# Attention phase: the PSUM split between score banks and row-maximum banks, with score and exp semaphores counted per head

A Trainium2 kernel in raw Bass, reviewed for correctness before it was run.

## The reference

~~~python
import numpy as np
import jax
import jax.numpy as jnp
def _softmax(x, axis=-1):
    return jax.nn.softmax(x, axis=axis)
def _gelu(x):
    return jax.nn.gelu(x, approximate=True)
def _silu(x):
    return jax.nn.silu(x)
def _sigmoid(x):
    return jax.nn.sigmoid(x)
def _layernorm(x, axis=-1, eps=1e-05):
    m = jnp.mean(x, axis=axis, keepdims=True)
    v = jnp.var(x, axis=axis, keepdims=True)
    return (x - m) / jnp.sqrt(v + eps)
def _scatter_add(tgt, idx, src, axis=0):
    return tgt.at[idx].add(src)
def _segment_sum(src, seg, n):
    return jax.ops.segment_sum(src, seg, n)
kernel_name = 'mk_seq_preln_d1_jaxref_r4_bbcf32'
def setup_inputs(seed: int=0):
    np.random.seed(seed)
    _w = jnp.asarray
    def _L0_attn_setup():
        import jax, jax.numpy as jnp
        import numpy as np
        B, S, D_IN = (2, 512, 512)
        D_OUT, DL, H = (512, 128, 16)
        DH = D_OUT // H
        key = jax.random.key(seed)
        ks = jax.random.split(key, 20)
        g = lambda k, shp: jax.random.normal(k, shp, dtype=jnp.float32) * 0.02
        return {'x': jax.random.normal(ks[0], (B, S, D_IN), dtype=jnp.float32), 'wq_w': g(ks[1], (D_IN, D_OUT)), 'wq_b': g(ks[2], (D_OUT,)), 'wk_w': g(ks[3], (D_IN, D_OUT)), 'wk_b': g(ks[4], (D_OUT,)), 'wkl_w': g(ks[5], (D_OUT, DL)), 'wkl_b': g(ks[6], (DL,)), 'wv_w': g(ks[7], (D_IN, D_OUT)), 'wv_b': g(ks[8], (D_OUT,)), 'wvl_w': g(ks[9], (D_OUT, DL)), 'wvl_b': g(ks[10], (DL,)), 'upk_w': g(ks[11], (H, DL, DH)), 'upk_b': g(ks[12], (H, DH)), 'upv_w': g(ks[13], (H, DL, DH)), 'upv_b': g(ks[14], (H, DH)), 'wo_w': g(ks[15], (D_OUT, D_OUT)), 'wo_b': g(ks[16], (D_OUT,))}
    _L0_attn_in = _L0_attn_setup()
    def _L0_ffn_setup():
        import jax, jax.numpy as jnp
        import numpy as np
        NUM_EXPERTS = 8
        TOP_K = 2
        ROUTED_SCALE = 1.0
        D_MODEL = 512
        D_FFN = 352
        key = jax.random.key(seed)
        ks = jax.random.split(key, 8)
        s = 0.02
        return {'hidden_states': jax.random.normal(ks[0], (2, 256, D_MODEL), jnp.float32), 'gate_w': jax.random.normal(ks[1], (NUM_EXPERTS, D_MODEL), jnp.float32) * s, 'w_gate': jax.random.normal(ks[2], (NUM_EXPERTS, D_MODEL, D_FFN), jnp.float32) * s, 'w_up': jax.random.normal(ks[3], (NUM_EXPERTS, D_MODEL, D_FFN), jnp.float32) * s, 'w_down': jax.random.normal(ks[4], (NUM_EXPERTS, D_FFN, D_MODEL), jnp.float32) * s, 'sw_gate': jax.random.normal(ks[5], (D_MODEL, D_FFN), jnp.float32) * s, 'sw_up': jax.random.normal(ks[6], (D_MODEL, D_FFN), jnp.float32) * s, 'sw_down': jax.random.normal(ks[7], (D_FFN, D_MODEL), jnp.float32) * s}
    _L0_ffn_in = _L0_ffn_setup()
    _d = {'L0_attn_x': _L0_attn_in['x'], 'L0_attn_wq_w': _L0_attn_in['wq_w'], 'L0_attn_wq_b': _L0_attn_in['wq_b'], 'L0_attn_wk_w': _L0_attn_in['wk_w'], 'L0_attn_wk_b': _L0_attn_in['wk_b'], 'L0_attn_wkl_w': _L0_attn_in['wkl_w'], 'L0_attn_wkl_b': _L0_attn_in['wkl_b'], 'L0_attn_wv_w': _L0_attn_in['wv_w'], 'L0_attn_wv_b': _L0_attn_in['wv_b'], 'L0_attn_wvl_w': _L0_attn_in['wvl_w'], 'L0_attn_wvl_b': _L0_attn_in['wvl_b'], 'L0_attn_upk_w': _L0_attn_in['upk_w'], 'L0_attn_upk_b': _L0_attn_in['upk_b'], 'L0_attn_upv_w': _L0_attn_in['upv_w'], 'L0_attn_upv_b': _L0_attn_in['upv_b'], 'L0_attn_wo_w': _L0_attn_in['wo_w'], 'L0_attn_wo_b': _L0_attn_in['wo_b'], 'L0_ffn_gate_w': _L0_ffn_in['gate_w'], 'L0_ffn_w_gate': _L0_ffn_in['w_gate'], 'L0_ffn_w_up': _L0_ffn_in['w_up'], 'L0_ffn_w_down': _L0_ffn_in['w_down'], 'L0_ffn_sw_gate': _L0_ffn_in['sw_gate'], 'L0_ffn_sw_up': _L0_ffn_in['sw_up'], 'L0_ffn_sw_down': _L0_ffn_in['sw_down']}
    _x0 = _d['L0_attn_x']
    _d['L0_attn_x'] = jax.random.normal(jax.random.fold_in(jax.random.key(seed), 1), (2, 2048, 512), dtype=_x0.dtype)
    del _x0
    return _d
def reference(L0_attn_x, L0_attn_wq_w, L0_attn_wq_b, L0_attn_wk_w, L0_attn_wk_b, L0_attn_wkl_w, L0_attn_wkl_b, L0_attn_wv_w, L0_attn_wv_b, L0_attn_wvl_w, L0_attn_wvl_b, L0_attn_upk_w, L0_attn_upk_b, L0_attn_upv_w, L0_attn_upv_b, L0_attn_wo_w, L0_attn_wo_b, L0_ffn_gate_w, L0_ffn_w_gate, L0_ffn_w_up, L0_ffn_w_down, L0_ffn_sw_gate, L0_ffn_sw_up, L0_ffn_sw_down):
    def _L0_attn_ref(x, wq_w, wq_b, wk_w, wk_b, wkl_w, wkl_b, wv_w, wv_b, wvl_w, wvl_b, upk_w, upk_b, upv_w, upv_b, wo_w, wo_b):
        import jax, jax.numpy as jnp
        import numpy as np
        B, S, D_IN = (2, 512, 512)
        D_OUT, DL, H = (512, 128, 16)
        DH = D_OUT // H
        b, s, _ = x.shape
        k_lat = (x @ wk_w + wk_b) @ wkl_w + wkl_b
        v_lat = (x @ wv_w + wv_b) @ wvl_w + wvl_b
        q = (x @ wq_w + wq_b).reshape(b, s, H, DH).transpose(0, 2, 1, 3)
        k = jnp.einsum('bsl,hld->bhsd', k_lat, upk_w) + upk_b[None, :, None, :]
        v = jnp.einsum('bsl,hld->bhsd', v_lat, upv_w) + upv_b[None, :, None, :]
        scores = jnp.einsum('bhqd,bhkd->bhqk', q, k) / jnp.sqrt(jnp.float32(DH))
        causal = jnp.tril(jnp.ones((s, s), dtype=bool))
        scores = jnp.where(causal[None, None], scores, -jnp.inf)
        attn = jax.nn.softmax(scores, axis=-1)
        out = jnp.einsum('bhqk,bhkd->bhqd', attn, v)
        out = out.transpose(0, 2, 1, 3).reshape(b, s, D_OUT)
        return out @ wo_w + wo_b
    def _L0_ffn_ref(hidden_states, gate_w, w_gate, w_up, w_down, sw_gate, sw_up, sw_down):
        import jax, jax.numpy as jnp
        import numpy as np
        NUM_EXPERTS = 8
        TOP_K = 2
        ROUTED_SCALE = 1.0
        D_MODEL = 512
        D_FFN = 352
        B, S, D = hidden_states.shape
        x = hidden_states.reshape(-1, D)
        T = x.shape[0]
        logits = jnp.einsum('td,ed->te', x.astype(jnp.float32), gate_w)
        probs = jax.nn.softmax(logits, axis=-1)
        topk_w, topk_ids = jax.lax.top_k(probs, TOP_K)
        topk_w = topk_w / jnp.sum(topk_w, axis=-1, keepdims=True)
        gates = jnp.zeros((T, NUM_EXPERTS), jnp.float32).at[jnp.arange(T)[:, None], topk_ids].add(topk_w)
        gates = gates.astype(x.dtype)
        g = jnp.einsum('td,edf->etf', x, w_gate)
        u = jnp.einsum('td,edf->etf', x, w_up)
        h = jax.nn.silu(g) * u
        down = jnp.einsum('etf,efd->etd', h, w_down)
        routed = jnp.einsum('te,etd->td', gates, down)
        routed = routed * ROUTED_SCALE
        shared = jax.nn.silu(x @ sw_gate) * (x @ sw_up) @ sw_down
        out = routed + shared
        return out.reshape(B, S, D)
    x = L0_attn_x
    x = x + _L0_attn_ref(_layernorm(x, axis=-1), L0_attn_wq_w, L0_attn_wq_b, L0_attn_wk_w, L0_attn_wk_b, L0_attn_wkl_w, L0_attn_wkl_b, L0_attn_wv_w, L0_attn_wv_b, L0_attn_wvl_w, L0_attn_wvl_b, L0_attn_upk_w, L0_attn_upk_b, L0_attn_upv_w, L0_attn_upv_b, L0_attn_wo_w, L0_attn_wo_b)
    x = x + _L0_ffn_ref(_layernorm(x, axis=-1), L0_ffn_gate_w, L0_ffn_w_gate, L0_ffn_w_up, L0_ffn_w_down, L0_ffn_sw_gate, L0_ffn_sw_up, L0_ffn_sw_down)
    return x
_drawn_inputs = setup_inputs
def setup_inputs(seed=0):
    import zlib
    import numpy as np
    out = dict(_drawn_inputs(seed))
    spreads = {}
    factors = {'L0_attn_wq_w': 8.0,
     'L0_attn_wq_b': 8.0,
     'L0_attn_wk_w': 8.0,
     'L0_attn_wk_b': 200.0,
     'L0_attn_wkl_w': 8.0,
     'L0_attn_wkl_b': 200.0,
     'L0_attn_wv_w': 8.0,
     'L0_attn_wv_b': 8.0,
     'L0_attn_wvl_w': 8.0,
     'L0_attn_wvl_b': 30.317,
     'L0_attn_upk_w': 8.0,
     'L0_attn_upk_b': 200.0,
     'L0_attn_upv_w': 8.0,
     'L0_attn_upv_b': 48.72,
     'L0_attn_wo_w': 5.837,
     'L0_attn_wo_b': 81.669,
     'L0_ffn_gate_w': 8.0,
     'L0_ffn_w_gate': 8.0,
     'L0_ffn_w_up': 8.0,
     'L0_ffn_w_down': 8.0,
     'L0_ffn_sw_gate': 8.0,
     'L0_ffn_sw_up': 8.0,
     'L0_ffn_sw_down': 8.0}
    for name, (base, spread) in spreads.items():
        noise = np.random.default_rng([zlib.crc32(name.encode()), seed]).standard_normal(out[name].shape)
        drawn = base * np.exp(spread * noise) if base else spread * noise
        out[name] = jnp.asarray(drawn.astype(out[name].dtype))
    for name, factor in factors.items():
        out[name] = (out[name] * factor).astype(out[name].dtype)
    return out
~~~

## The kernel before

This version passed the check below.

Parts that the change does not touch are left out, as marked.

~~~python
from contextlib import ExitStack
import concourse.bass as bass
from concourse import mybir
F32 = mybir.dt.float32
F32R = mybir.dt.float32r
I32 = mybir.dt.int32
U32 = mybir.dt.uint32
ALU = mybir.AluOpType
ACT = mybir.ActivationFunctionType
AX = mybir.AxisListType
P = 128
BATCH, SEQ, D = 2, 2048, 512
T = BATCH * SEQ
H, DH, DL = 16, 32, 128
KD = D // P
CH = 512
NCH = T // CH
CPB = SEQ // CH
TPC = CH // P
EPS = 1e-5
E = 8
F = 352
FS = [(0, P), (P, P), (2 * P, F - 2 * P)]
NF = len(FS)
NT = T // P
class Alloc:
    def __init__(self, nc, ctx):
        self.nc, self.ctx = nc, ctx
    def sb(self, name, shape, dt=F32):
        return self.ctx.enter_context(self.nc.sbuf_tensor(name, shape, dt))
    def bank(self, name, cols=512, dt=F32):
        return self.ctx.enter_context(self.nc.psum_tensor(name, [P, cols], dt))
    def sem(self, name):
        return self.ctx.enter_context(self.nc.semaphore(name))
# ... lines 35 to 50 left out
def phase_project(nc, x, w, scratch):
    with ExitStack() as ctx:
# ... lines 53 to 74 left out
        vo = al.sb("a_vo", [P, TPC, D])
        tb = [al.bank(f"a_tb{n}") for n in range(KD)]
        ob = [al.bank(f"a_ob{n}") for n in range(4)]
        s_kv = al.sem("a_wk_wv_in")
        s_w = al.sem("a_weights_in")
# ... lines 80 to 98 left out
        s_out = al.sem("a_bank_read")
        s_st = al.sem("a_stored")
        s_free = al.sem("a_stage_free")
        NP = 2 + KD + KD + TPC
        Q0, K0, V0 = 2, 2 + KD, 2 + 2 * KD
        with nc.Block() as block:
            @block.sync
            def _(sp):
                with nc.allow_non_contiguous_dma(reason="bias columns"):
                    for n, name in ((1, "wk_w"), (2, "wv_w"), (0, "wq_w")):
                        sp.dma_start(wstage[:, n], w[name].rearrange("(k p) n -> p k n", p=P)).then_inc(s_kv if n else s_w, 16)
                    for n, name in enumerate(("wkl_w", "wvl_w")):
                        sp.dma_start(lat[:, n], w[name].rearrange("(k p) n -> p k n", p=P)).then_inc(s_w, 16)
# ... lines 112 to 120 left out
                def store(c):
                    rows = "(k p) t -> p k t"
                    sp.wait_ge(s_out, c * NP + K0)
                    sp.dma_start(scratch["qh"][c].rearrange(rows, p=P), f32(qh[:])).then_inc(s_st, 16)
                    sp.dma_start(scratch["ql"][c].rearrange(rows, p=P), f32(ql[:])).then_inc(s_st, 16)
                    sp.wait_ge(s_out, c * NP + V0)
                    sp.dma_start(scratch["kh"][c].rearrange(rows, p=P), f32(kh[:])).then_inc(s_st, 16)
                    sp.dma_start(scratch["kl"][c].rearrange(rows, p=P), f32(kl[:])).then_inc(s_st, 16)
                    sp.wait_ge(s_out, c * NP + NP)
                    sp.dma_start(scratch["v"][c].rearrange("(t p) n -> p t n", p=P), vo[:]).then_inc(s_st, 16)
                    sp.wait_ge(s_st, c * 80 + 80)
                    sp.nop().then_inc(s_free, 1)
                with sp.Fori(0, NCH) as c:
# ... lines 134 to 150 left out
            def _(act):
# ... lines 152 to 167 left out
                def high(c, js, first=False):
                    for j in js:
                        if j == Q0 and not first:
                            act.wait_ge(s_free, c)
                        act.wait_ge(s_mm, c * NP + j + 1)
                        dst, bias = (
                            (lh[:, j], bcol[:, 4, 2 + j:3 + j]) if j < Q0 else
                            (qh[:, j - Q0], bcol[:, 0, j - Q0:j - Q0 + 1]) if j < K0 else
                            (kh[:, j - K0], bcol[:, 3, j - K0:j - K0 + 1]))
                        act.activation(dst, ob[j % 4][:], ACT.Identity, bias=bias).then_inc(s_hi, 1)
# ... lines 178 to 188 left out
            def _(v):
# ... lines 190 to 208 left out
                def low(c, js):
                    for j in js:
                        if j < V0:
                            v.wait_ge(s_hi, c * V0 + j + 1)
                            dst, hi, bias = (
                                (ll[:, j], lh[:, j], bcol[:, 4, 2 + j:3 + j]) if j < Q0 else
                                (ql[:, j - Q0], qh[:, j - Q0], bcol[:, 0, j - Q0:j - Q0 + 1]) if j < K0 else
                                (kl[:, j - K0], kh[:, j - K0], bcol[:, 3, j - K0:j - K0 + 1]))
                            ins = v.scalar_tensor_tensor(out=dst, in0=ob[j % 4][:], scalar=bias, in1=f32(hi), op0=ALU.add, op1=ALU.subtract)
                        else:
                            v.wait_ge(s_mm, c * NP + j + 1)
                            ins = v.tensor_tensor(vo[:, j - V0], ob[j % 4][:], vb[:], ALU.add)
# ... lines 221 to 240 left out
            def _(pe):
# ... lines 242 to 271 left out
                def products(c, js, first=False):
                    for j in js:
                        if not (first and j < 4):
                            pe.wait_ge(s_out, c * NP + (j - 3 if j >= 4 else -((NP - 1 - j) % 4)))
                        bank = ob[j % 4][:]
                        if j < K0:
                            if j == 0:
                                pe.wait_ge(s_xl, c * KD + KD)
                            for k in range(KD):
                                wh, wl = ((fh[:, j, k], fl[:, j, k]) if j < Q0 else
                                          (wqh[:, k, (j - Q0) * P:(j - Q0 + 1) * P], wql[:, k, (j - Q0) * P:(j - Q0 + 1) * P]))
                                ins = mm3(nc, bank, wh, wl, xh[:, k], xl[:, k], k == 0, k == KD - 1)
                        elif j < V0:
                            m = j - K0
                            ins = mm3(nc, bank, uh[:, 0, m * P:(m + 1) * P], ul[:, 0, m * P:(m + 1) * P], lh[:, 0], ll[:, 0], True, True)
                        else:
                            t = j - V0
                            ins = mm3(nc, bank, lh[:, 1, t * P:(t + 1) * P], ll[:, 1, t * P:(t + 1) * P], uh[:, 1], ul[:, 1], True, True)
                        ins.then_inc(s_mm, 1)
                pe.wait_ge(s_split, 5)
# ... lines 292 to 300 left out
GPB = H // 4
NG = BATCH * GPB
HG = 4
PAIRS = 2
NQ = SEQ // CH
SCALE = 1.0 / DH ** 0.5
POOL_TILES = ((), (0, 1, 2, 4, 5), (0, 1, 2, 4, 5, 7, 8), (0, 1, 2, 4, 5, 7, 8, 10, 11, 12))
FINISH = (2, 4, 4, 2)
KRING = 6
# ... lines 310 to 317 left out
def key_chunk_before(it, j):
    before = NQ * it + j - KRING
    return divmod(before, NQ) if before >= 0 else None
def attention_plan(units, steps, first_step):
    stream, pending, turn_at = [], None, {}
# ... lines 323 to 353 left out
    for u, (it, q) in enumerate(units):
        at = 0
        if it:
            at = first_step[u - NQ + 1] + 5
            kb = key_chunk_before(it, q)
            if kb is not None:
                at = max(at, first_step[NQ * kb[0] + NQ - 1] + 2 * TPC * (kb[1] + 1) + 5)
        released.append(at)
    due = [max(first_step[u] - 6, 0) for u in range(len(units))]
    start = turn_at[0] + 1
    upto, pos = [], start
    for n in range(len(steps)):
        slope = 0.0
        for u in range(len(units)):
            if turn_at[u] >= pos:
                slope = max(slope, (total[turn_at[u] + 1] - total[pos]) / max(rooms[due[u]] - rooms[n], 1400))
        upto_cost = slope * (rooms[n + 1] - rooms[n]) + (total[pos] if n == 0 else carry)
        while pos < len(stream) and total[pos] + costs[pos] / 2 < upto_cost:
            if stream[pos][0] == "max" and released[stream[pos][1]] > n:
                upto_cost = total[pos]
                break
# ... lines 375 to 378 left out
    for n in range(len(steps)):
        for i in range(upto[n - 1] if n else start, upto[n]):
            if stream[i][0] == "turn":
                turn_step[stream[i][1]] = n
# ... lines 383 to 391 left out
        self.rin = al.sb("rin", [P, KD, CH])
def load_attention(dma, scratch, c, ahead):
    return dma(ahead.oin[:], scratch["oT"][bass.ds(c, 1)].rearrange("c (k p) t -> p (c k) t", p=P))
def load_rows(dma, x, c, xin):
    return dma(xin[:], x[bass.ds(c * CH, CH), :].rearrange("(t p) n -> p t n", p=P))
def load_reciprocals(dma, scratch, c, ahead):
    loads = []
    for j in range(H // KD):
        src = scratch["rsum"][bass.ds(c, 1), bass.ds(j, 1), :]
        src = bass.AP(src.tensor, src.offset, [[0, DH], [H // KD * CH, KD], [1, CH]])
        loads.append(dma(ahead.rin[j * DH:(j + 1) * DH], src))
    return loads
def batch_rows(scratch, name, b):
    return scratch[name][b * CPB:(b + 1) * CPB].rearrange("c h t -> (c h) t")
def phase_attention(nc, x, w, scratch, ahead):
    units, steps, first_step = attention_steps()
    stream, start, upto, turn_at, turn_step = attention_plan(units, steps, first_step)
    NS, NU = len(steps), len(units)
    NPB, NST, NMX = 8, 2, 2
    KR = HG * DH - DH
    MROW = KR
    maxes_before = [0]
    for what in stream:
        maxes_before.append(maxes_before[-1] + (what[0] == "max"))
    pool_ops, one_ops = [], []
    for n, (u, q, kt, p) in enumerate(steps):
        if kt in POOL_TILES[q]:
            if kt != POOL_TILES[q][0]:
                pool_ops.append(n)
        elif p:
            one_ops.append(n)
    summed = [u for u, (it, q) in enumerate(units) if POOL_TILES[q]]
    def masked(n):
        u, q, kt, p = steps[n]
        return TPC * PAIRS * u + PAIRS * (kt - TPC * q) + p
    def item_shares(n):
        here, there = upto[n - 1] if n else start, upto[n]
        return [here + (there - here) * k // 3 for k in range(4)]
    def pool_count(n):
# ... lines 431 to 442 left out
    def unit_ending(n, offset):
        for u in range(NU):
            if first_step[u + 1] + (offset[units[u][1]] if isinstance(offset, tuple) else offset) == n:
                return u
        return None
    with ExitStack() as ctx:
        al = Alloc(nc, ctx)
        ident = al.sb("b_ident", [P, P])
        ones = al.sb("b_ones", [P, DH])
        qb = al.sb("b_q", [MROW + 1, HG, SEQ], F32R)
        kb = al.sb("b_k", [MROW + 1, HG, KRING * CH], F32R)
        vbuf = al.sb("b_v", [P, SEQ // P, HG * DH])
        pt = [al.sb(f"b_pt{n}", [P, 2, CH]) for n in range(NPB)]
        acc = [al.sb(f"b_acc{n}", [P, HG, CH]) for n in range(2)]
        mpart = [al.sb(f"b_mpart{n}", [P, TPC, HG, NQ]) for n in range(2)]
        mt = [al.sb(f"b_mt{n}", [P, TPC, MROW + 1]) for n in range(2)]
        rows = [al.sb(f"b_rows{n}", [MROW + 1, CH], F32R) for n in range(2)]
        ost = [al.sb(f"b_ost{n}", [P, CH]) for n in range(2)]
        sst = [al.sb(f"b_sst{n}", [P, CH]) for n in range(2)]
        sooner = al.sb("b_sooner", [P, P])
        later = al.sb("b_later", [P, CH])
        unread = [al.sb(f"b_unread{n}", [P, CH], mybir.dt.bfloat16) for n in range(2)]
        stb = [al.bank(f"b_st{n}", 2 * CH) for n in range(NST)]
        mxb = [al.bank(f"b_mx{n}") for n in range(NMX)]
        ob, sb = al.bank("b_ob"), al.bank("b_sb")
        sums, rsum = al.sb("b_sums", [CPB * H, CH]), al.sb("b_rsum", [CPB * H, CH])
        s_cst = al.sem("b_constants_made")
        s_set = al.sem("b_buffers_set")
        s_ahead = al.sem("b_weights_in")
        s_sum = al.sem("b_sums_in")
        s_rec = al.sem("b_reciprocals_made")
        s_rst = al.sem("b_reciprocals_stored")
        s_first = al.sem("b_chunk_in")
        s_q = [al.sem(f"b_q{j}_in") for j in range(NQ)]
        s_k = [[al.sem(f"b_k{j}_in{n}") for n in range(2)] for j in range(NQ)]
        s_v = [al.sem(f"b_v{j}_in") for j in range(NQ)]
        s_item = al.sem("b_item_made")
        s_red = al.sem("b_partial_max")
        s_mcol = al.sem("b_max_columns")
        s_turn = al.sem("b_max_rows")
        s_row = [al.sem(f"b_row{j}_in") for j in range(NQ)]
        s_st = al.sem("b_scores_made")
        s_msk = al.sem("b_scores_masked")
        s_exp = al.sem("b_exp_made")
        s_pv = al.sem("b_values_used")
        s_one = al.sem("b_ones_used")
# ... lines 489 to 494 left out
        NCST = 7
        NSET = 3
        with nc.Block() as block:
            @block.gpsimd
            def _(g):
# ... lines 500 to 503 left out
                                pattern=[[1, P]], channel_multiplier=-1).then_inc(s_cst, 1)
                g.memset(ones[:], 1.0).then_inc(s_cst, 1)
                g.memset(later[:], 0.0).then_inc(s_cst, 1)
                g.wait_ge(s_cst, 6)
                g.affine_select(out=later[:, CH - P:], in_=later[:, CH - P:], compare_op=ALU.is_ge, fill=-1e30, base=0,
                                pattern=[[-1, P]], channel_multiplier=1).then_inc(s_cst, 1)
                for i, n in enumerate(pool_ops):
                    u, q, kt, p = steps[n]
                    f = summed.index(u)
                    out = acc[f % 2][:, 2 * p:2 * p + 2]
                    lo = max(kt - TPC * q, 0) * P
                    so_far = out
                    if kt == POOL_TILES[q][1]:
                        so_far = pt[(n - PAIRS * (kt - POOL_TILES[q][0])) % NPB][:]
                        if f >= 2:
                            g.wait_ge(s_fin, f - 1)
                    else:
                        g.wait_ge(s_add, i - 1)
                    g.wait_ge(s_exp, n + 1)
                    if kt == POOL_TILES[q][1]:
                        assert lo == 0
                    g.tensor_tensor(out[:, :, lo:], so_far[:, :, lo:], pt[n % NPB][:, :, lo:], ALU.add).then_inc(s_add, 1)
            @block.sync
            def _(sp):
                def load_q(it, j):
                    b, g = divmod(it, GPB)
                    for n, name in enumerate(("qh", "ql", "qh")):
                        src = scratch[name][b * CPB + j, g * P:(g + 1) * P, :].rearrange("(h d) t -> d h t", h=HG)
                        sp.dma_start(f32(qb[n * DH:(n + 1) * DH, :, j * CH:(j + 1) * CH]), src).then_inc(s_q[j], 16)
                def load_k(it, j):
                    b, g = divmod(it, GPB)
                    at = key_slot(it, j) * CH
                    for n, name in enumerate(("kh", "kh", "kl")):
                        src = scratch[name][b * CPB + j, g * P:(g + 1) * P, :].rearrange("(h d) t -> d h t", h=HG)
                        sp.dma_start(f32(kb[n * DH:(n + 1) * DH, :, at:at + CH]), src).then_inc(s_k[j][it % 2], 16)
                def load_v(it, j):
                    b, g = divmod(it, GPB)
                    src = scratch["v"][b * CPB + j, :, g * P:(g + 1) * P].rearrange("(t k) d -> k t d", k=P)
                    sp.dma_start(vbuf[:, TPC * j:TPC * (j + 1), :], src).then_inc(s_v[j], 16)
                def turn_rows(u):
                    it, q = units[u]
                    sp.wait_ge(s_turn, u + 1)
                    src = f32(rows[u % 2][0:MROW + 1:DH, :])
                    sp.dma_start(f32(qb[MROW:MROW + 1, :, q * CH:(q + 1) * CH]), src).then_inc(s_row[q], 16)
                def store_out(u):
                    it, q = units[u]
# ... lines 550 to 562 left out
                            sp.dma_start(ahead.gw[:, k], w["gate_w"][:, k * P:(k + 1) * P].rearrange("e p -> p e")).then_inc(s_ahead, 16)
                    load_ffn(sp.dma_start, FfnRaw(ahead.raw), w["sw_gate"], w["sw_up"], w["sw_down"], s_ahead)
                for j in range(NQ):
                    load_q(0, j)
                    load_k(0, j)
                    if j == 0:
                        load_v(0, 0)
                for j in range(1, NQ):
                    load_v(0, j)
                load_k(1, 0)
                load_k(1, 1)
                turn_rows(0)
                for n in range(NS):
                    u, q, kt, p = steps[n]
                    it = units[u][0]
                    if n and kt == 0 and p == 0:
                        jt, j = units[u - 1]
                        if jt + 1 < NG:
                            sp.wait_ge(s_st, n)
                            load_q(jt + 1, j)
                        later = NQ * jt + j + KRING
                        if j == NQ - 1 and later < NG * NQ:
                            load_k(*divmod(later, NQ))
                    if q == NQ - 1 and kt % TPC == 0 and p == 0 and kt:
                        later = NQ * it + kt // TPC - 1 + KRING
                        if later < NG * NQ:
                            sp.wait_ge(s_st, n)
                            load_k(*divmod(later, NQ))
                    for s in range(NU):
                        if turn_step.get(s) == n:
                            turn_rows(s)
                    at = n - 4
                    if at >= 0:
                        vu, vq, vkt, vp = steps[at]
                        if vq == NQ - 1 and vkt % TPC == TPC - 1 and vp and units[vu][0] + 1 < NG:
                            sp.wait_ge(s_pv, (at + 1) // 2)
                            load_v(units[vu][0] + 1, vkt // TPC)
                    done = unit_ending(n, 3)
                    if done is not None:
                        store_out(done)
                    done = unit_ending(n, tuple(f + 2 for f in FINISH))
                    if done is not None:
                        store_sums(done)
                    if n == first_step[NQ * (NG - 3)]:
                        load_weights()
# ... lines 608 to 627 left out
            def _(v):
                def partial_max(i):
# ... lines 630 to 634 left out
                    if c == q:
                        v.tensor_tensor_reduce(unread[i % 2][:, 0:w], mxb[i % NMX][:, 0:w], later[:, CH - w:], 1.0, -3e38,
                                               ALU.add, ALU.max, part).then_inc(s_red, 1)
                    else:
                        v.tensor_reduce(part, mxb[i % NMX][:, 0:w], AX.X, ALU.max).then_inc(s_red, 1)
                    if (t, h, c) == (TPC - 1, HG - 1, q):
                        v.wait_ge(s_red, maxes_before[i + 1])
                        v.tensor_reduce(mt[u % 2][:, :, 0:MROW + 1:DH], mpart[u % 2][:, :, :, 0:q + 1],
                                        AX.X, ALU.max, negate=True).then_inc(s_mcol, 1)
                v.memset(f32(kb[MROW:MROW + 1]), 1.0).then_inc(s_set, 1)
                for n in range(2):
                    v.memset(mt[n][:], 0.0).then_inc(s_set, 1)
                v.wait_ge(s_set, NSET)
                v.wait_ge(s_cst, NCST)
                for i in range(start):
                    if stream[i][0] == "max":
                        partial_max(i)
                def mask(n):
                    u, q, kt, p = steps[n]
                    d = kt - TPC * q
                    block = stb[n % NST][:].rearrange("k (h q) -> k h q", h=2)[:, :, d * P:(d + 1) * P]
                    v.wait_ge(s_st, n + 1)
                    v.tensor_tensor(block, block, sooner[:].unsqueeze(1).to_broadcast([P, 2, P]), ALU.add).then_inc(s_msk, 1)
                for n in range(NS):
                    here, _, some, there = item_shares(n)
                    for i in range(here, some):
                        if stream[i][0] == "max":
                            partial_max(i)
                    if steps[n][2] >= TPC * steps[n][1]:
                        mask(n)
                    for i in range(some, there):
                        if stream[i][0] == "max":
                            partial_max(i)
                    if n == first_step[NQ * NG - 2]:
                        v.wait_ge(s_sum, 16)
                        v.reciprocal(rsum[:], sums[:]).then_inc(s_rec, 1)
            @block.scalar
            def _(act):
                def exps(n):
                    u, q, kt, p = steps[n]
                    lo = max(kt - TPC * q, 0) * P
                    if kt >= TPC * q:
                        act.wait_ge(s_msk, masked(n) + 1)
                    else:
                        act.wait_ge(s_st, n + 1)
                    before = n - NPB
                    if before >= 0:
                        act.wait_ge(s_pv, before // 2 + 1)
                        if steps[before][2] in POOL_TILES[steps[before][1]]:
                            act.wait_ge(s_add, pool_count(before))
                        else:
                            act.wait_ge(s_one, ones_count(before))
                    act.activation(pt[n % NPB][:, :, lo:], stb[n % NST][:].rearrange("k (h q) -> k h q", h=2)[:, :, lo:],
                                   ACT.Exp, scale=SCALE).then_inc(s_exp, 1)
                def copy_rows(u):
                    act.wait_ge(s_item, turn_at[u] + 1)
                    if u >= 2:
                        act.wait_ge(s_row[units[u - 2][1]], 16 * (units[u - 2][0] + 1))
                    act.activation(rows[u % 2][:], mxb[turn_at[u] % NMX][0:MROW + 1, :], ACT.Copy).then_inc(s_turn, 1)
                def read_out(u):
                    act.wait_ge(s_pv, first_step[u + 1] // 2)
                    if u >= 2:
                        act.wait_ge(s_ost[u % 2], 16 * (u // 2))
                    act.activation(ost[u % 2][:], ob[:], ACT.Copy).then_inc(s_oev, 1)
                def read_sums(u):
                    if u in summed:
                        act.wait_ge(s_fin, summed.index(u) + 1)
                    else:
                        act.wait_ge(s_one, ones_total(u))
                    if u >= 2:
                        act.wait_ge(s_sst[u % 2], 16 * (u // 2))
                    act.activation(sst[u % 2][:], sb[:], ACT.Copy).then_inc(s_sev, 1)
# ... lines 707 to 721 left out
            def _(pe):
                def item(i):
                    what = stream[i]
                    bank = mxb[i % NMX]
                    if i >= NMX:
                        if stream[i - NMX][0] == "max":
                            pe.wait_ge(s_red, maxes_before[i - NMX + 1])
                        else:
                            pe.wait_ge(s_turn, stream[i - NMX][1] + 1)
                    if what[0] == "max":
                        _, u, t, h, c = what
                        it, q = units[u]
                        w = min(CH, (TPC * q + t + 1) * P - c * CH)
                        if (t, h, c) == (0, 0, 0):
                            pe.wait_ge(s_q[q], 48 * (it + 1))
                        if (t, h) == (0, 0) and c == q:
                            pe.wait_ge(s_k[c][it % 2], 48 * (it // 2 + 1))
                        at = key_slot(it, c) * CH
                        ins = pe.matmul(bank[:, 0:max(w, 2 * P)], qb[0:KR, h, q * CH + t * P:q * CH + (t + 1) * P],
                                        kb[0:KR, h, at:at + max(w, 2 * P)], start=True, stop=True)
                        ins.then_inc(s_item, 1)
                    else:
                        u = what[1]
                        pe.wait_ge(s_mcol, u + 1)
                        for t in range(TPC):
                            ins = pe.transpose(bank[0:MROW + 1, t * P:(t + 1) * P], mt[u % 2][:, t, :], ident[:])
                        ins.then_inc(s_item, 1)
                def score(n, j):
                    u, q, kt, p = steps[n]
                    it = units[u][0]
                    d = kt - TPC * q
                    lo = min(max(d, 0) * P, 2 * P)
                    if j == 0:
                        if n >= NST:
                            pe.wait_ge(s_exp, n - NST + 1)
                        if kt == 0 and p == 0:
                            pe.wait_ge(s_row[q], 16 * (it + 1))
                    at = key_slot(it, kt // TPC) * CH + kt % TPC * P
                    h = 2 * p + j
                    ins = pe.matmul(stb[n % NST][:, j * CH + lo:(j + 1) * CH], kb[:, h, at:at + P],
                                    qb[:, h, q * CH + lo:(q + 1) * CH], start=True, stop=True)
                    if j:
                        ins.then_inc(s_st, 1)
                def values(m):
                    u, q, kt, _ = steps[2 * m]
                    it = units[u][0]
                    lo = max(kt - TPC * q, 0) * P
                    pe.wait_ge(s_exp, 2 * m + 2)
                    if kt == 0 and u:
                        pe.wait_ge(s_oev, u)
                    if q == kt // TPC and kt % TPC == 0:
                        pe.wait_ge(s_v[q], 16 * (it + 1))
                    for h in range(HG):
                        ins = pe.matmul(ob[h * DH:(h + 1) * DH, lo:], vbuf[:, kt, h * DH:(h + 1) * DH],
                                        pt[(2 * m + h // 2) % NPB][:, h % 2, lo:],
                                        start=(kt == 0), stop=(kt == TPC * q + TPC - 1))
                    ins.then_inc(s_pv, 1)
                def count_ones(m):
                    u, q, kt, _ = steps[2 * m]
                    if kt in POOL_TILES[q]:
                        return
                    lo = max(kt - TPC * q, 0) * P
                    begin = min(k for k in range(TPC * (q + 1)) if k not in POOL_TILES[q])
                    if kt == begin and u:
                        pe.wait_ge(s_sev, u)
                    for h in range(HG):
                        ins = pe.matmul(sb[h * DH:(h + 1) * DH, lo:], ones[:],
                                        pt[(2 * m + h // 2) % NPB][:, h % 2, lo:],
                                        start=(kt == begin), stop=(kt == TPC * q + TPC - 1 and not POOL_TILES[q]))
                    ins.then_inc(s_one, 1)
                def finish(u):
# ... lines 793 to 801 left out
                for n in range(NS):
                    here, *some = item_shares(n)
                    score(n, 0)
                    for i in range(here, some[0]):
                        item(i)
                    if n % 2 and n >= 3:
                        values((n - 3) // 2)
                        count_ones((n - 3) // 2)
# ... lines 810 to 814 left out
                    done = unit_ending(n, FINISH)
                    if done is not None and done in summed:
                        finish(done)
                values(NS // 2 - 1)
# ... lines 819 to 834 left out
def load_ffn(dma, wt, gate, up, down, sem):
# ... lines 836 to 838 left out
    dma(wt.d[0:FS[-1][1], NF - 1], down[(NF - 1) * P:F]).then_inc(sem, 16)
def gate_up(nc, bank, wt, which, f, xh, xl):
    lo, w = FS[f]
    for k in range(KD):
        ins = mm3(nc, bank[0:w, :], wt.guh[:, which, k, lo:lo + w], wt.gul[:, which, k, lo:lo + w],
                  xh[:, k], xl[:, k], k == 0, k == KD - 1)
    return ins
def down(nc, bank, wt, hh, hl, t, slices=range(NF)):
    for f in slices:
        w = FS[f][1]
        ins = mm3(nc, bank, hh[0:w, f, t * P:(t + 1) * P], hl[0:w, f, t * P:(t + 1) * P],
                  wt.dh[0:w, f], wt.dl[0:w, f], f == 0, f == NF - 1)
    return ins
def phase_shared(nc, x, scratch, ahead):
    with ExitStack() as ctx:
# ... lines 854 to 877 left out
        lg = al.sb("c_lg", [P, TPC, E])
        ab = [al.bank(f"c_ab{n}") for n in range(2)]
        lb = al.bank("c_lb")
        fb = [al.bank(f"c_fb{n}") for n in range(5)]
        s_vpass, s_gpass, s_ppass = al.sem("c_vector_passed"), al.sem("c_pool_passed"), al.sem("c_tensor_passed")
        s_cst = al.sem("c_constants_made")
# ... lines 884 to 917 left out
        with nc.Block() as block:
# ... lines 919 to 978 left out
            def _(act):
# ... lines 980 to 1006 left out
                act.activation(wt.guh[:], wt.gu[:], ACT.Copy).then_inc(s_wh, 1)
                for raw, hi, lo in wt.down_parts():
                    act.activation(hi, raw, ACT.Copy).then_inc(s_wh, 1)
                x_high(0)
# ... lines 1011 to 1024 left out
            def _(v):
# ... lines 1026 to 1080 left out
                v.tensor_tensor(wt.gul[:], wt.gu[:], f32(wt.guh[:]), ALU.subtract).then_inc(s_wl, 1)
                for raw, hi, lo in wt.down_parts():
                    v.tensor_tensor(lo, raw, f32(hi), ALU.subtract).then_inc(s_wl, 1)
                residual(0, first=True)
                norm(0, first=True)
# ... lines 1086 to 1108 left out
            def _(pe):
                NFB = 2 * NF + TPC
# ... lines 1111 to 1140 left out
                def hidden(c, f, first=False):
                    for which in range(2):
                        n = 2 * f + which
                        if n >= 5:
                            pe.wait_ge(s_sg, c * NF + (n - 5) // 2 + 1)
                        elif n and not first:
                            pe.wait_ge(s_acc, (c - 1) * TPC + n)
                        elif not first:
# ... lines 1149 to 1183 left out
SLOTS = 512
NB = (2 * T + E * (SLOTS - 1)) // SLOTS
TPB = SLOTS // P
def phase_route(nc, keep, w, scratch):
    with ExitStack() as ctx:
        al = Alloc(nc, ctx)
        NC = NB * TPB
# ... lines 1191 to 1215 left out
        at_col = [al.sb(f"d_at_column{n}", [P, NT, NC]) for n in range(2)]
        pre, tob = al.bank("d_pre"), al.bank("d_totals")
        idb = al.bank("d_idb")
        s_in = al.sem("d_logits_in")
        s_w = al.sem("d_weights_in")
# ... lines 1221 to 1227 left out
        NCST = 9
        with nc.Block() as block:
            @block.vector
            def _(v):
# ... lines 1232 to 1238 left out
                def over(ap, n, axis):
                    return ap.unsqueeze(axis).to_broadcast([P, n, E] if axis == 1 else [P, ap.shape[1], n])
                v.wait_ge(s_cst, NCST)
                v.wait_ge(s_in, 16)
                src = lg
                for n in range(2):
                    step(v.tensor_reduce(m[n][:], src[:], AX.X, ALU.max), "max2" if n else None)
                    step(v.tensor_tensor(a[:], src[:], over(m[n][:], E, 2), ALU.is_equal))
                    step(v.tensor_tensor(b2[:], a[:], rank[:], ALU.mult))
# ... lines 1248 to 1318 left out
            def _(act):
                act.wait_ge(s_v, marks["gap"])
                act.activation(ex[:], ex[:], ACT.Exp).then_inc(s_ex, 1)
            @block.tensor
            def _(pe):
# ... lines 1324 to 1328 left out
                for n in range(2):
# ... lines 1330 to 1332 left out
                    for t in range(NT):
                        ins = pe.matmul(idb[:, 0:NC], at_lane[n][:, t], at_col[n][:, t],
                                        start=(n == 0 and t == 0), stop=(n == 1 and t == NT - 1))
                ins.then_inc(s_it, 1)
def fetch_expert(nc, sp, keep, w, b, raw, sem):
# ... lines 1338 to 1341 left out
def phase_experts(nc, keep, w, scratch):
    with ExitStack() as ctx:
# ... lines 1344 to 1352 left out
        y = al.sb("e_y", [P, TPB, D])
        tbk = [al.bank(f"e_tb{n}") for n in range(2)]
        fb = [al.bank(f"e_fb{n}") for n in range(2 * NF)]
        WP = 4
        def parts(n):
# ... lines 1358 to 1377 left out
        def turns(b, n):
            return b // 2 + 1 if isinstance(b, int) else (b - n) // 2 + 1
        with nc.Block() as block:
            @block.sync
# ... lines 1382 to 1399 left out
            def _(g):
                make_identity(g, ident, s_cst, 0)
                def gather(b, n, first=False, last=False):
                    if not (isinstance(b, int) and b < 2):
                        g.wait_ge(s_t, (b - 1) * KD)
                    g.tensor_copy(idx[n][:], keep["token"][:, bass.ds(b * TPB, TPB)]).then_inc(s_idx, 1)
# ... lines 1406 to 1444 left out
            def _(v):
                def split(b, n, some):
                    for j, (raw, hi, lo) in list(enumerate(parts(n)))[some]:
                        v.wait_ge(s_wh, b * WP + j + 1)
                        v.tensor_tensor(lo, raw, f32(hi), ALU.subtract).then_inc(s_wl, 1)
                def x_low(b, n, ks):
                    for k in ks:
# ... lines 1452 to 1504 left out
def phase_combine(nc, keep, scratch, out):
    RING = 4
# ... lines 1507 to 1555 left out
INS = ['L0_attn_x', 'L0_attn_wq_w', 'L0_attn_wq_b', 'L0_attn_wk_w', 'L0_attn_wk_b', 'L0_attn_wkl_w', 'L0_attn_wkl_b',
# ... lines 1557 to 1559 left out
def program(nc, ins, out):
    w = {n.split("_", 2)[2]: ap for n, ap in ins.items()}
    x = ins['L0_attn_x'].rearrange("b s d -> (b s) d")
    def dram(name, shape, dt=F32):
        return nc.dram_tensor(name, shape, dt, kind="Internal").ap()
# ... lines 1565 to 1590 left out
_OUTS = [((BATCH, SEQ, D), 'float32')]
def kernel(**inputs):
# ... lines 1593 to 1598 left out
    for name in INS:
        a = _np.ascontiguousarray(inputs[name])
        arrays[f"in_{name}_dram"] = a
        ins[name] = nc.dram_tensor(f"in_{name}_dram", a.shape, _mybir.dt.from_np(a.dtype), kind="ExternalInput").ap()
    shape, dtype = _OUTS[0]
    out = nc.dram_tensor("out_0_dram", shape, _mybir.dt.from_np(_np.dtype(dtype)), kind="ExternalOutput").ap()
# ... lines 1605 to 1608 left out
~~~

## The change

The attention phase used two double-bank score buffers and two row-maximum banks. The change turns the score space into a ring of three single banks, one per head of a pair, and gives the freed bank to the row-maximum stream, which then has three. `s_st` and `s_exp` now count half steps, so the tensor engine can refill a score bank once that head's exponential is done. The maximum stream can also run one item further ahead of the vector engine.

~~~diff
--- before.py
+++ after.py
@@ -406,9 +406,9 @@
 def phase_attention(nc, x, w, scratch, ahead):
     units, steps, first_step = attention_steps()
     stream, start, upto, turn_at, turn_step = attention_plan(units, steps, first_step)
     NS, NU = len(steps), len(units)
-    NPB, NST, NMX = 8, 2, 2
+    NPB, NST, NMX = 8, 3, 3
     KR = HG * DH - DH
     MROW = KR
     maxes_before = [0]
     for what in stream:
@@ -461,9 +461,9 @@
         sst = [al.sb(f"b_sst{n}", [P, CH]) for n in range(2)]
         sooner = al.sb("b_sooner", [P, P])
         later = al.sb("b_later", [P, CH])
         unread = [al.sb(f"b_unread{n}", [P, CH], mybir.dt.bfloat16) for n in range(2)]
-        stb = [al.bank(f"b_st{n}", 2 * CH) for n in range(NST)]
+        stb = al.bank("b_st", NST * CH)[:].rearrange("k (n q) -> k n q", n=NST)
         mxb = [al.bank(f"b_mx{n}") for n in range(NMX)]
         ob, sb = al.bank("b_ob"), al.bank("b_sb")
         sums, rsum = al.sb("b_sums", [CPB * H, CH]), al.sb("b_rsum", [CPB * H, CH])
         s_cst = al.sem("b_constants_made")
@@ -518,9 +518,9 @@
                         if f >= 2:
                             g.wait_ge(s_fin, f - 1)
                     else:
                         g.wait_ge(s_add, i - 1)
-                    g.wait_ge(s_exp, n + 1)
+                    g.wait_ge(s_exp, 2 * n + 2)
                     if kt == POOL_TILES[q][1]:
                         assert lo == 0
                     g.tensor_tensor(out[:, :, lo:], so_far[:, :, lo:], pt[n % NPB][:, :, lo:], ALU.add).then_inc(s_add, 1)
             @block.sync
@@ -577,17 +577,17 @@
                     it = units[u][0]
                     if n and kt == 0 and p == 0:
                         jt, j = units[u - 1]
                         if jt + 1 < NG:
-                            sp.wait_ge(s_st, n)
+                            sp.wait_ge(s_st, 2 * n)
                             load_q(jt + 1, j)
                         later = NQ * jt + j + KRING
                         if j == NQ - 1 and later < NG * NQ:
                             load_k(*divmod(later, NQ))
                     if q == NQ - 1 and kt % TPC == 0 and p == 0 and kt:
                         later = NQ * it + kt // TPC - 1 + KRING
                         if later < NG * NQ:
-                            sp.wait_ge(s_st, n)
+                            sp.wait_ge(s_st, 2 * n)
                             load_k(*divmod(later, NQ))
                     for s in range(NU):
                         if turn_step.get(s) == n:
                             turn_rows(s)
@@ -651,10 +651,11 @@
                         partial_max(i)
                 def mask(n):
                     u, q, kt, p = steps[n]
                     d = kt - TPC * q
-                    block = stb[n % NST][:].rearrange("k (h q) -> k h q", h=2)[:, :, d * P:(d + 1) * P]
-                    v.wait_ge(s_st, n + 1)
+                    one, two = sorted((2 * n + j) % NST for j in range(2))
+                    block = stb[:, one:two + 1:two - one, d * P:(d + 1) * P]
+                    v.wait_ge(s_st, 2 * n + 2)
                     v.tensor_tensor(block, block, sooner[:].unsqueeze(1).to_broadcast([P, 2, P]), ALU.add).then_inc(s_msk, 1)
                 for n in range(NS):
                     here, _, some, there = item_shares(n)
                     for i in range(here, some):
@@ -672,21 +673,21 @@
             def _(act):
                 def exps(n):
                     u, q, kt, p = steps[n]
                     lo = max(kt - TPC * q, 0) * P
-                    if kt >= TPC * q:
-                        act.wait_ge(s_msk, masked(n) + 1)
-                    else:
-                        act.wait_ge(s_st, n + 1)
                     before = n - NPB
                     if before >= 0:
                         act.wait_ge(s_pv, before // 2 + 1)
                         if steps[before][2] in POOL_TILES[steps[before][1]]:
                             act.wait_ge(s_add, pool_count(before))
                         else:
                             act.wait_ge(s_one, ones_count(before))
-                    act.activation(pt[n % NPB][:, :, lo:], stb[n % NST][:].rearrange("k (h q) -> k h q", h=2)[:, :, lo:],
-                                   ACT.Exp, scale=SCALE).then_inc(s_exp, 1)
+                    for j in range(2):
+                        if kt >= TPC * q:
+                            act.wait_ge(s_msk, masked(n) + 1)
+                        else:
+                            act.wait_ge(s_st, 2 * n + j + 1)
+                        act.activation(pt[n % NPB][:, j, lo:], stb[:, (2 * n + j) % NST, lo:], ACT.Exp, scale=SCALE).then_inc(s_exp, 1)
                 def copy_rows(u):
                     act.wait_ge(s_item, turn_at[u] + 1)
                     if u >= 2:
                         act.wait_ge(s_row[units[u - 2][1]], 16 * (units[u - 2][0] + 1))
@@ -750,24 +751,21 @@
                     u, q, kt, p = steps[n]
                     it = units[u][0]
                     d = kt - TPC * q
                     lo = min(max(d, 0) * P, 2 * P)
-                    if j == 0:
-                        if n >= NST:
-                            pe.wait_ge(s_exp, n - NST + 1)
-                        if kt == 0 and p == 0:
-                            pe.wait_ge(s_row[q], 16 * (it + 1))
+                    if 2 * n + j >= NST:
+                        pe.wait_ge(s_exp, 2 * n + j - NST + 1)
+                    if kt == 0 and p == 0 and j == 0:
+                        pe.wait_ge(s_row[q], 16 * (it + 1))
                     at = key_slot(it, kt // TPC) * CH + kt % TPC * P
                     h = 2 * p + j
-                    ins = pe.matmul(stb[n % NST][:, j * CH + lo:(j + 1) * CH], kb[:, h, at:at + P],
-                                    qb[:, h, q * CH + lo:(q + 1) * CH], start=True, stop=True)
-                    if j:
-                        ins.then_inc(s_st, 1)
+                    pe.matmul(stb[:, (2 * n + j) % NST, lo:], kb[:, h, at:at + P],
+                              qb[:, h, q * CH + lo:(q + 1) * CH], start=True, stop=True).then_inc(s_st, 1)
                 def values(m):
                     u, q, kt, _ = steps[2 * m]
                     it = units[u][0]
                     lo = max(kt - TPC * q, 0) * P
-                    pe.wait_ge(s_exp, 2 * m + 2)
+                    pe.wait_ge(s_exp, 4 * m + 4)
                     if kt == 0 and u:
                         pe.wait_ge(s_oev, u)
                     if q == kt // TPC and kt % TPC == 0:
                         pe.wait_ge(s_v[q], 16 * (it + 1))
~~~

## The check

The check is the build for the chip, then a run in the instruction-level simulator with its race detector on. The run must end, and the outputs must be finite and agree with the reference within bounds. The ways it can end:

A. it passes
B. a data race: two accesses to the same memory (SBUF, PSUM or DRAM) that nothing orders, a PSUM bank conflict among them
C. a semaphore race: a wait that different increments can meet, or an increment or clear that is not ordered with a wait and can change what the wait sees
D. deadlock or hang: instructions wait on each other for ever, whether the build finds the cycle, the simulator stops, or the run times out
E. NaN or inf turns up in an output or on the way
F. wrong values: finite, but they differ from the reference by more than the check allows
G. a read of memory that was never written or still holds another tile's data, or an access out of bounds
H. the build refuses the kernel: no space, an operand or instruction that the hardware rules do not allow, or a check of the builder such as low-precision accumulation
I. the chip stops the program with an error

## The review, before the run

**PSUM space.** Before: 2×2 + 2 + 2 = 8 banks. After: 3 + 3 + 2 = 8. Each matmul output `stb[:, (2 * n + j) % NST, lo:]` stays within one 512-column bank. Safe.

**Score ring.** Let g = 2n + j. The tensor engine waits `s_exp` ≥ g − 2, so half step g − 3, the last reader of that bank, has finished. `exps` waits `s_st` ≥ g + 1, or the mask. `mask(n)` waits 2n + 2, so both halves exist. It runs before either exp of its step, so the refill is ordered after it too. Safe.

**Mask slice.** The pairs are (0,1), (0,2), (1,2), giving `0:2:1`, `0:3:2`, `1:3:1`, each two banks. For (0,2) the skipped bank 1 may be under a write by `score(n + 1, 0)`. The strided pattern does not touch it.

**Rescaled waits.** The visible waits are consistent:
- Pool waits 2n + 2.
- `values(m)` waits 4m + 4, covering steps 2m and 2m + 1.
- The sync engine waits `s_st` 2n before reloading q or k.
- `count_ones` follows `values` on the same engine and needs no `s_exp` wait of its own.
- Each of the two semaphores is incremented by one engine in the visible code. Some lines of this phase are not shown.

**Deadlock.** `score(n, 0)` needs the exps of step n − 2, as before. `score(n, 1)` now needs only the first exp of step n − 1. That exp needs `score(n − 1, ·)`, its mask, and values about six steps back. The vector engine takes the first two thirds of a step's maxima before `mask(n)`. No cycle is visible.

**Maximum banks.** `item(i)` waits for the reader of item i − NMX, and `mxb[i % NMX]` follows NMX everywhere. The banks are safe. `mpart` and `mt` are ordered through `s_mcol`, the turn item and `s_item`, which do not depend on NMX.

**Least trusted: `unread`.** The discarded output of `tensor_tensor_reduce` goes to `unread[i % 2]`. There are still two of these buffers, and the index does not use NMX. No visible line directly orders write i after write i − 2. The order came indirectly:
- With NMX = 2, `item(i)` waited `s_red` ≥ `maxes_before[i - 1]`, so reduction i − 2 was complete.
- The vector engine then waits for item i. The lines holding that wait are not shown, but it must be there to read the bank.
- With NMX = 3, `item(i)` waits only for `maxes_before[i - 2]`, that is reduction i − 3.

With numbers: unit 0 has q = 0, so every maximum is diagonal (`c == q`) and writes `unread`. Items 0 and 2 both write `unread[0][:, 0:128]`. `item(2)` now skips the wait because `i >= NMX` is false. The old kernel waited there for `s_red` ≥ 1. Item 3 waits for reduction 0 while it shares `unread[1]` with item 1. For q = 1, with c innermost, diagonal items mostly come every second index, so those share parity as well.

Both writes are on the vector engine, so the question is whether program order counts as ordering. The Trainium skill's VectorE page says the DRAIN is not a data-visibility fence between dependent instructions on that engine. It measures read-after-write, not this write pair.

The code itself treats program order as insufficient. It waits on `s_red` before reading `mpart`. It waits on its own memsets with `v.wait_ge(s_set, NSET)` before overwriting `mt` columns. It also keeps two copies of a buffer nobody reads, which makes sense only if overlapping writes must be ordered. A hidden wait in `partial_max` or a detector that accepts in-order writes would save it.

**Numerics.** The arithmetic is the same. The bytes in `unread` never reach an output, so a race there would not change values.

Chances: A 24%, B 66%, C 2%, D 3%, E 0.5%, F 1%, G 1%, H 2%, I 0.5%.

Forecast: B

## The result

The version failed with a data race.

~~~text
RaceCondition: Single-core race (core 0)
WRITE(b_unread0) without proper synchronization with prior op WRITE(b_unread0) which is DVE instruction #249, but this WRITE is only synchronized with DVE instructions through #248.
Prior Instruction I-2480 : DVE TENSOR_TENSOR_REDUCE_ADD_MAX wait:S[b_item_made]>=1 out=[dt.bfloat16@b_unread0_set:[[512, 128], [1, 128]], dt.float32@b_mpart0_set:[[64, 128], [1, 1]]] in=[dt.float32@b_mx0_set:[[512, 128], [1, 128]], dt.float32@b_later_set+384:[[512, 128], [1, 128]], -300000000000000000000000000000000000000, 1] isa_opcode=174 verify=True op_name=TENSOR_TENSOR_REDUCE_ADD_MAX rd1_en=True subdim=0 shape=CustomDveShape.TTSS imm2=0.0 row=1 perf_max=0 stateful=False 
Current Instruction I-2484 : DVE TENSOR_TENSOR_REDUCE_ADD_MAX wait:S[b_item_made]>=3 out=[dt.bfloat16@b_unread0_set:[[512, 128], [1, 128]], dt.float32@b_mpart0_set+8:[[64, 128], [1, 1]]] in=[dt.float32@b_mx2_set:[[512, 128], [1, 128]], dt.float32@b_later_set+384:[[512, 128], [1, 128]], -300000000000000000000000000000000000000, 1] isa_opcode=174 verify=True op_name=TENSOR_TENSOR_REDUCE_ADD_MAX rd1_en=True subdim=0 shape=CustomDveShape.TTSS imm2=0.0 row=1 perf_max=0 stateful=False 
~~~

## The repair

A later version passed the same check. Against the failing version:

~~~diff
--- before.py
+++ after.py
@@ -455,19 +455,19 @@
         pt = [al.sb(f"b_pt{n}", [P, 2, CH]) for n in range(NPB)]
         acc = [al.sb(f"b_acc{n}", [P, HG, CH]) for n in range(2)]
         mpart = [al.sb(f"b_mpart{n}", [P, TPC, HG, NQ]) for n in range(2)]
         mt = [al.sb(f"b_mt{n}", [P, TPC, MROW + 1]) for n in range(2)]
         rows = [al.sb(f"b_rows{n}", [MROW + 1, CH], F32R) for n in range(2)]
         ost = [al.sb(f"b_ost{n}", [P, CH]) for n in range(2)]
         sst = [al.sb(f"b_sst{n}", [P, CH]) for n in range(2)]
         sooner = al.sb("b_sooner", [P, P])
         later = al.sb("b_later", [P, CH])
-        unread = [al.sb(f"b_unread{n}", [P, CH], mybir.dt.bfloat16) for n in range(2)]
+        unread = [al.sb(f"b_unread{n}", [P, CH], mybir.dt.bfloat16) for n in range(NMX)]
         stb = al.bank("b_st", NST * CH)[:].rearrange("k (n q) -> k n q", n=NST)
         mxb = [al.bank(f"b_mx{n}") for n in range(NMX)]
         ob, sb = al.bank("b_ob"), al.bank("b_sb")
         sums, rsum = al.sb("b_sums", [CPB * H, CH]), al.sb("b_rsum", [CPB * H, CH])
         s_cst = al.sem("b_constants_made")
         s_set = al.sem("b_buffers_set")
         s_ahead = al.sem("b_weights_in")
         s_sum = al.sem("b_sums_in")
         s_rec = al.sem("b_reciprocals_made")
@@ -627,19 +627,19 @@
             @block.vector
             def _(v):
                 def partial_max(i):
                     _, u, t, h, c = stream[i]
                     q = units[u][1]
                     w = min(CH, (TPC * q + t + 1) * P - c * CH)
                     v.wait_ge(s_item, i + 1)
                     part = mpart[u % 2][:, t, h, c:c + 1]
                     if c == q:
-                        v.tensor_tensor_reduce(unread[i % 2][:, 0:w], mxb[i % NMX][:, 0:w], later[:, CH - w:], 1.0, -3e38,
+                        v.tensor_tensor_reduce(unread[i % NMX][:, 0:w], mxb[i % NMX][:, 0:w], later[:, CH - w:], 1.0, -3e38,
                                                ALU.add, ALU.max, part).then_inc(s_red, 1)
                     else:
                         v.tensor_reduce(part, mxb[i % NMX][:, 0:w], AX.X, ALU.max).then_inc(s_red, 1)
                     if (t, h, c) == (TPC - 1, HG - 1, q):
                         v.wait_ge(s_red, maxes_before[i + 1])
                         v.tensor_reduce(mt[u % 2][:, :, 0:MROW + 1:DH], mpart[u % 2][:, :, :, 0:q + 1],
                                         AX.X, ALU.max, negate=True).then_inc(s_mcol, 1)
                 v.memset(f32(kb[MROW:MROW + 1]), 1.0).then_inc(s_set, 1)
                 for n in range(2):
~~~

## Which parts matter

Each of these was run through the same check:

- only the part of the repair at lines 464 to 464 (from `unread = [al.sb(f"b_unread{n}", [P, CH], mybir.dt.bfloat16) for n in r`) of the failing version: failed with a data race, as before
- only the part of the repair at lines 636 to 636 (from `v.tensor_tensor_reduce(unread[i % 2][:, 0:w], mxb[i % NMX][:, 0:w], la`) of the failing version: was refused by the build ("IndexError: list index out of range /   line 1575, in program: phase_attention(nc, x, w, scratch, ahead) /   line 627, in phase_attention: @block.vector")

## Why

The change raises `NMX` from 2 to 3, so the row-maximum stream cycles through three PSUM banks. The discarded output of the diagonal reduction still goes to `unread[i % 2]`, and `unread` still has two buffers. Its reuse distance stays at two items, while the wait that used to cover that distance moves to three.

**The old order.** `item(i)` on the tensor engine waits for the reader of item `i - NMX`. With `NMX` at 2, `item(2)` waited for `s_red` to reach `maxes_before[1]`, which is 1, so reduction 0 had completed. `item(2)` then raised `s_item` to 3. `partial_max(2)` begins with `v.wait_ge(s_item, i + 1)`, so it waited for that value. The vector engine's write to `unread[0]` was therefore ordered after reduction 0, by a path through the tensor engine that existed to protect the bank.

**The new order.** With `NMX` at 3, `if i >= NMX` is false for `i` = 2, so `item(2)` waits for no reduction. It can raise `s_item` to 3 while reduction 0 is still running. Item 3 is the first to wait for reduction 0. In general, the bank waits put `partial_max(i)` after reduction `i - 3`, but where items `i` and `i - 2` are both diagonal it writes the buffer of reduction `i - 2`.

**The message.** The prior instruction waits `S[b_item_made]>=1` and reads `b_mx0`, so it is `partial_max(0)`. The current one waits `S[b_item_made]>=3` and reads `b_mx2`, so it is `partial_max(2)`. Their `mpart` outputs differ: `b_mpart0_set` and `b_mpart0_set+8`. The offset of 8 is two heads of `NQ` = 4 columns. Both write 128 columns of `b_unread0`. The checker says the second write is synchronised only through DVE instruction #248, while the first is #249. Both are on the vector engine, and program order was not counted as ordering this pair.

**The repair.** It has two lines: the allocation becomes `range(NMX)` and the index becomes `unread[i % NMX]`. The runs of parts decide their roles.
- The allocation alone fails with the race as before, because index `i % 2` never reaches the third buffer.
- The index alone is refused by the build with `IndexError: list index out of range`, because only two buffers exist.

Both are needed. The index line restores the order and the allocation makes it legal.

This is a cure, not a way round the checker. Buffer `i % NMX` was last written by reduction `i - NMX` if that item was a diagonal maximum, and `item(i)` waits for exactly that reduction before `s_item` rises. If item `i - NMX` was a turn or an off-diagonal maximum, it wrote no `unread`. Any older write to that buffer is covered by the same waits of earlier items, which the tensor engine issued first.

The three-bank score ring, the per-head counts of `s_st` and `s_exp`, and the strided mask slice are unchanged by the repair, and the repaired version passed. They have nothing to do with this fault.

The evidence does not show which instruction #248 is. It also does not show whether a direct wait on `s_red` before each reuse would have served, with two buffers kept; not run.

## On a chip

Probably only the checker objects: no printed line reads `unread`, and the maximum goes to a separate column of `mpart`, so overlapping writes to the discarded buffer should not change a result. This rests on the printed code. The Trainium skill's VectorE page measures same-engine read-after-write without a semaphore as unsafe but does not measure two writes, and no chip run is shown.

## The review in hindsight

The forecast was right, and it named the buffer, the items and the bytes that the tool later reported: items 0 and 2 on `unread[0][:, 0:128]`.

The deciding step was to notice an index, `unread[i % 2]`, with a ring length that `NMX` does not drive, and then to ask which wait had ordered writes `i` and `i - 2`. Working out `item(2)` with `if i >= NMX` showed that the wait for `s_red` had gone. To judge whether program order on one engine would count, the review used the code's own habits, such as `v.wait_ge(s_set, NSET)` after its own memsets, and the result bears that out.

It kept two escapes open: a wait hidden in `partial_max`, and a detector that accepts in-order writes. The repair prints `partial_max` in full, and its only wait before the write is the one on `s_item`. The message closes the second escape.

The claim that diagonal items for q = 1 mostly come every second index assumes that `c` is the innermost loop of the stream. The lines that build the stream are left out, so this was not established, but the forecast did not need it.

## What to carry to other kernels

When a ring gets deeper, find every buffer indexed by the same counter, scratch outputs that nobody reads included, and check that each is still ordered at its own reuse distance. A wait written to protect one ring may silently order another, and deepening the first moves that wait later. The checker here did not accept program order on the vector engine as ordering two writes to the same bytes. Change the buffer count and the index together: the count alone left the race, and the index alone did not build.
